# A change to a kernel

A Trainium2 kernel in raw Bass. Each change is traced through the code before it is run; then its result is given, and at the end why.

## The inputs

The reference program's inputs, by name, type and shape:

~~~text
x: float32 [128, 128, 2048]
cond_128: float32 [128, 128]
fside_S_0: float32 [128]
L0_cond_W0: float32 [128, 128]
L0_cond_b0: float32 [128]
L0_cond_W1: float32 [128, 128]
L0_cond_b1: float32 [128]
L0_cond_W2: float32 [128, 8]
L0_cond_b2: float32 [8]
L0_cond_weight: float32 [8, 128, 128, 1]
L0_cond_bias_k: float32 [8, 128]
L1_cond_weight: float32 [128, 32, 9]
L1_cond_c_weight: float32 [128, 128]
L2_cond_W0: float32 [128, 128]
L2_cond_b0: float32 [128]
L2_cond_W1: float32 [128, 128]
L2_cond_b1: float32 [128]
L2_cond_W2: float32 [128, 8]
L2_cond_b2: float32 [8]
L2_cond_weight: float32 [8, 128, 128, 1]
L2_cond_bias_k: float32 [8, 128]
L3_cond_weight: float32 [128, 32, 9]
L3_cond_c_weight: float32 [128, 128]
~~~

## The kernel

This version passes the check below.

~~~python
import concourse.bass as bass
from concourse import mybir
from contextlib import ExitStack
def build_cond_resid(nc, x, small, mix_w, mix_b, conv_w, consts, scratch, out):
    fp32 = mybir.dt.float32
    f32r = mybir.dt.float32r
    ALU = mybir.AluOpType
    ACT = mybir.ActivationFunctionType
    AX_X = mybir.AxisListType.X
    B, C, T = x.shape
    PAIRS = B // 2
    PH = 4
    G = 4
    CG = C // G
    N = T // PH
    OFF = 3
    K = mix_b.shape[0]
    SMALL = small.shape[1]
    NL = 4
    Q = 4
    QW = C * C // Q
    QB = QW // N
    HALO = N + 2
    HIGH, LOW = 0, 1
    LOADS = 3
    CHUNKS = 4
    ctx = ExitStack()
    with ctx:
        def sb(name, shape, dt=fp32):
            return ctx.enter_context(nc.sbuf_tensor(name, shape, dt))
        def sem(name):
            return ctx.enter_context(nc.semaphore(name))
        x_t = sb("x_t", [128, 2, T])
        pw = sb("pw", [128, 2, 2, PH, N], f32r)
        cv = sb("cv", [128, 2, 2, G, HALO], f32r)
        chan = sb("chan", [128, 2, PH, N])
        chan_out = sb("chan_out", [128, PH, 2, N])
        ph_in = {1: sb("ph_in1", [128, G, 2, N]), 3: sb("ph_in3", [128, G, 2, N])}
        out_t = sb("out_t", [128, 2, T])
        m_raw = {l: sb(f"m_raw{l}", [128, 2, C]) for l in (0, 2)}
        m_parts = {l: sb(f"m_parts{l}", [128, 2, 2, C], f32r) for l in (0, 2)}
        bias = [sb(f"bias{l}", [128, 2, G]) for l in range(NL)]
        conv_parts = {l: sb(f"conv_parts{l}", [128, 2, G, OFF, 128], f32r) for l in (1, 3)}
        bias_table = sb("bias_table", [128, B, NL * G])
        ps = ctx.enter_context(nc.psum_tensor("ps", [128, 8, N], fp32))
        conv_raw = sb("conv_raw", [128, G * OFF * 128])
        consts_sb = sb("consts_sb", [128, 134])
        ident = consts_sb[:, 0:128]
        w_low = consts_sb[:, 128:129]
        a_low = consts_sb[:, 129:130]
        in_quarter = consts_sb[:, 130:134]
        def flat(tile, pattern):
            return tile[:].rearrange(f"lane {pattern} -> lane ({pattern})")
        mix_raw = [flat(out_t, "s t"), flat(ph_in[3], "g s n")]
        mix_high = flat(pw, "s r p n")[:, 0:QW]
        mix_parts = flat(cv, "s r g n")[:, 0:QW]
        room_r = flat(cv, "s r g n")[:, QW:]
        room = flat(chan, "s p n")
        CHAN_OUT, PH_IN1, OUT_T, CHAN, PH_IN3 = range(5)
        stage = [flat(chan_out, "p s n"), flat(ph_in[1], "g s n"), flat(out_t, "s t"), room, flat(ph_in[3], "g s n")]
        SLOT = (CHAN_OUT, PH_IN1, CHAN, OUT_T, CHAN, PH_IN3, OUT_T, PH_IN3)
        taken = {"room": 0, "room_r": 0}
        def part_of(name, shape):
            width = 1
            for n in shape[1:]:
                width *= n
            first = taken[name]
            taken[name] += width
            view = (room if name == "room" else room_r)[0:shape[0], first:first + width]
            names = "abcd"[:len(shape) - 1]
            return view if len(shape) == 2 else view.rearrange(
                f"p ({' '.join(names)}) -> p {' '.join(names)}", **dict(zip(names, shape[1:])))
        emb_sb = part_of("room", [128, B])
        mlp_w_sb = part_of("room", [128, 4, 128])
        ctx_w_sb = part_of("room", [128, 2, G, 128])
        mlp_b_sb = part_of("room", [128, 4])
        w2_sb = part_of("room", [128, 2, K])
        b2_sb = part_of("room", [128, 2, K])
        side_sb = part_of("room", [128, G])
        assert taken["room"] == SMALL
        mix_b_sb = part_of("room", [K, 2, 128])
        hidden0 = part_of("room", [128, 2, B])
        hidden1 = part_of("room", [128, 2, B])
        att_rep = part_of("room", [128, 2, 128])
        att_t = part_of("room", [128, 2, B])
        att_high = part_of("room_r", [128, 2, B])
        att_parts = part_of("room_r", [128, 2, B])
        att_q = part_of("room_r", [128, 2, Q, B])
        logits = sb("logits", [128, 2, K])
        expo = sb("expo", [128, 2, K])
        top, neg_max, total, inv = (sb(n, [128, 2]) for n in ("top", "neg_max", "total", "inv"))
        small_in = sem("small_in")
        mix_in = [sem(f"mix_in{l}") for l in range(2)]
        conv_in = sem("conv_in")
        hid0_mm, ctx_mm, hid1_mm = sem("hid0_mm"), sem("ctx_mm"), sem("hid1_mm")
        logit_mm, att_t_mm, mix_b_mm = sem("logit_mm"), sem("att_t_mm"), sem("mix_b_mm")
        agg_mm = sem("agg_mm")
        hid0_set, hid1_set, expo_set = sem("hid0_set"), sem("hid1_set"), sem("expo_set")
        mix_high_set, conv_high_set = sem("mix_high_set"), sem("conv_high_set")
        agg_act = sem("agg_act")
        dve_chain = sem("dve_chain")
        logits_set, ctx_read, att_set = sem("logits_set"), sem("ctx_read"), sem("att_set")
        att_t_set, att_q_set, mix_b_read = sem("att_t_set"), sem("att_q_set"), sem("mix_b_read")
        mix_set, conv_ident_set, conv_set = sem("mix_set"), sem("conv_ident_set"), sem("conv_set")
        agg_dve = sem("agg_dve")
        agg_set = sem("agg_set")
        zeros_set = sem("zeros_set")
        stored = [sem(f"stored{s}") for s in range(len(stage))]
        x_in = [sem(f"x_in{s}") for s in range(2)]
        m_in = {l: sem(f"m_in{l}") for l in (0, 2)}
        ph_moved = {l: [sem(f"ph_moved{l}_{g}") for g in range(G)] for l in (1, 3)}
        out_done = [sem(f"out_done{s}") for s in range(2)]
        mm = [sem(f"mm{l}") for l in range(NL)]
        evac = {l: sem(f"evac{l}") for l in (0, 2)}
        back_act = {l: sem(f"back_act{l}") for l in (1, 3)}
        back_dve = {l: sem(f"back_dve{l}") for l in (1, 3)}
        high_set = [[sem(f"high_set{l}_{s}") for s in range(2)] for l in range(NL)]
        low_dve = {l: sem(f"low_dve{l}") for l in (1, 3)}
        low_pool = [sem(f"low_pool{l}") for l in range(NL)]
        m_high_set = {l: sem(f"m_high_set{l}") for l in (0, 2)}
        m_set = {l: sem(f"m_set{l}") for l in (0, 2)}
        bias_set = [sem(f"bias_set{l}") for l in range(NL)]
        BACK_ACT = {1: (0, 2), 3: (0,)}
        BACK_DVE = {1: (1, 3), 3: (1, 2, 3)}
        LOW_DVE = {1: (1, 2, 3), 3: (0, 1, 2)}
        LOW_POOL = {1: (0,), 3: (3,)}
        def nth(j, s, k, mine=(0, 1, 2, 3)):
            return len(mine) * (2 * j + s) + mine.index(k) + 1
        def steps(engine, step):
            for i in range(3):
                step(i, False)
            with engine.Fori(3, PAIRS - 2) as i:
                step(i, True)
            for i in range(PAIRS - 2, PAIRS + 2):
                step(i, False)
        def has(i, inner, lag):
            return inner or 0 <= i - lag < PAIRS
        def bias_col(layer, s, g, p0=0, p1=128):
            return bias[layer][p0:p1, s, g:g + 1]
        def uses(n):
            return SLOT[:n].count(SLOT[n])
        block = ctx.enter_context(nc.Block())
        @block.sync
        def _(sp):
            sp.dma_start(room[:, 0:SMALL], small).then_inc(small_in, 16)
            sp.dma_start(consts_sb[:], consts).then_inc(small_in, 16)
            sp.dma_start(mix_b_sb, mix_b).then_inc(small_in, 16)
            sp.dma_start(mix_raw[0], mix_w[0]).then_inc(mix_in[0], 16)
            sp.dma_start(conv_raw[:], conv_w[0]).then_inc(conv_in, 16)
            sp.dma_start(mix_raw[1], mix_w[1]).then_inc(mix_in[1], 16)
            def store_quarter(n):
                sp.wait_ge(agg_set, n + 1)
                sp.dma_start(scratch[n // Q][:, n % Q * QW:(n % Q + 1) * QW], stage[SLOT[n]]).then_inc(stored[SLOT[n]], 16)
            def load_matrices(l, j):
                sp.dma_start(m_raw[l][:], scratch[l // 2][bass.ds(2 * j, 2)].rearrange("s (i o) -> i s o", i=C)).then_inc(m_in[l], 16)
            def load_x(j, s):
                sp.dma_start(x_t[:, s, :], x[2 * j + s]).then_inc(x_in[s], 16)
            for s in range(2):
                load_x(0, s)
            for n in range(Q):
                store_quarter(n)
            for n in range(Q):
                sp.wait_ge(stored[SLOT[n]], 16 * (uses(n) + 1))
            load_matrices(0, 0)
            for n in (4, 5):
                store_quarter(n)
            def to_phases(layer, j):
                for g in range(G):
                    for p in range(PH):
                        if g == 0:
                            sp.wait_ge(evac[layer - 1], nth(j, 1, p))
                        sp.dma_start(ph_in[layer][CG * p:CG * (p + 1), g], chan_out[CG * g:CG * (g + 1), p]).then_inc(ph_moved[layer][g], 16)
            def wait_parts(layer, j):
                sp.wait_ge(low_pool[layer], nth(j, 1, LOW_POOL[layer][-1], LOW_POOL[layer]))
                sp.wait_ge(low_dve[layer], nth(j, 1, LOW_DVE[layer][-1], LOW_DVE[layer]))
            def store_out(j, s):
                sp.wait_ge(back_act[3], nth(j, s, BACK_ACT[3][-1], BACK_ACT[3]))
                sp.wait_ge(back_dve[3], nth(j, s, BACK_DVE[3][-1], BACK_DVE[3]))
                sp.dma_start(out[2 * j + s], out_t[:, s, :]).then_inc(out_done[s], 16)
            def step(i, inner):
                if has(i, inner, 0):
                    if inner or i >= 1:
                        wait_parts(1, i - 1)
                    to_phases(1, i)
                if not inner and i == 0:
                    step(-1, False)
                    sp.wait_ge(conv_set, 1)
                    sp.dma_start(conv_raw[:], conv_w[1]).then_inc(conv_in, 16)
                    for n in (6, 7):
                        store_quarter(n)
                    for n in range(Q, 2 * Q):
                        sp.wait_ge(stored[SLOT[n]], 16 * (uses(n) + 1))
                    load_matrices(2, 0)
                if has(i, inner, 2):
                    store_out(i - 2, 0)
                    store_out(i - 2, 1)
                if has(i, inner, 1):
                    if has(i, inner, 2):
                        wait_parts(3, i - 2)
                    to_phases(3, i - 1)
                if inner or 1 <= i < PAIRS:
                    sp.wait_ge(m_set[2], i)
                    load_matrices(2, i)
                if inner or -1 <= i < PAIRS - 2:
                    sp.wait_ge(m_set[0], i + 2)
                    load_matrices(0, i + 2)
                    for s in range(2):
                        sp.wait_ge(low_pool[0], nth(i + 1, s, PH - 1))
                        load_x(i + 2, s)
            steps(sp, step)
            for s in range(2):
                sp.wait_ge(out_done[s], 16 * PAIRS)
        @block.tensor
        def _(pe):
            pe.wait_ge(small_in, 16 * LOADS)
            for l in range(2):
                nc.tensor.matmul(ps[:, l, 0:B], mlp_w_sb[:, 2 * l, :], emb_sb, start=True, stop=True).then_inc(hid0_mm, 1)
            for l in range(2):
                for g in range(G):
                    last = nc.tensor.matmul(ps[:, 2 + l, g * B:(g + 1) * B], ctx_w_sb[:, l, g, :], emb_sb, start=True, stop=True)
                last.then_inc(ctx_mm, 1)
            for l in range(2):
                pe.wait_ge(hid0_set, l + 1)
                nc.tensor.matmul(ps[:, 4 + l, 0:B], mlp_w_sb[:, 2 * l + 1, :], hidden0[:, l, :], start=True, stop=True).then_inc(hid1_mm, 1)
            for l in range(2):
                pe.wait_ge(hid1_set, l + 1)
                nc.tensor.matmul(ps[:, 6 + l, 0:K], hidden1[:, l, :], w2_sb[:, l, :], start=True, stop=True).then_inc(logit_mm, 1)
            for l in range(2):
                pe.wait_ge(att_set, l + 1)
                nc.tensor.matmul(ps[:, l, 0:B], att_rep[:, l, :], ident, start=True, stop=True).then_inc(att_t_mm, 1)
            for l in range(2):
                pe.wait_ge(att_t_set, l + 1)
                nc.tensor.matmul(ps[:, 4 + l, 0:B], mix_b_sb[:, l, :], att_t[0:K, l, :], start=True, stop=True).then_inc(mix_b_mm, 1)
            pe.wait_ge(att_q_set, 1)
            pe.wait_ge(ctx_read, 2)
            pe.wait_ge(mix_b_read, 2)
            def mixed_out(n):
                return lambda m: pe.wait_ge((agg_act, agg_dve)[m % 2], n * (QB // 2) + m // 2 + 1)
            def mix_quarter(n, wait_bank):
                for m in range(QB):
                    if m % (QB // CHUNKS) == 0:
                        pe.wait_ge(mix_set, n // Q * CHUNKS + m // (QB // CHUNKS) + 1)
                    wait_bank(m)
                    nc.tensor.matmul(ps[:, m, :], att_q[:, n // Q, n % Q, :], mix_parts[:, m * N:(m + 1) * N],
                                     start=True, stop=True).then_inc(agg_mm, 1)
            def free(k):
                pass
            for n in range(2 * Q - 1):
                mix_quarter(n, mixed_out(n - 1) if n else free)
            def pointwise(layer, j, s, wait_bank):
                for p in range(PH):
                    pe.wait_ge(low_pool[layer], nth(j, s, p))
                    wait_bank(p)
                    for n, (m, a) in enumerate(((HIGH, HIGH), (HIGH, LOW), (LOW, HIGH))):
                        last = nc.tensor.matmul(ps[:, p, :], m_parts[layer][:, m, s, :], pw[:, s, a, p, :],
                                                start=(n == 0), stop=(n == 2))
                    last.then_inc(mm[layer], 1)
            def convolution(layer, j, s, wait_bank):
                passes = [(w, a, o) for o in range(OFF) for w, a in ((HIGH, HIGH), (HIGH, LOW), (LOW, HIGH))]
                for g in range(G):
                    if g in LOW_DVE[layer]:
                        pe.wait_ge(low_dve[layer], nth(j, s, g, LOW_DVE[layer]))
                    else:
                        pe.wait_ge(low_pool[layer], nth(j, s, g, LOW_POOL[layer]))
                    wait_bank(g)
                    for n, (w, a, o) in enumerate(passes):
                        last = nc.tensor.matmul(ps[:, 4 + g, :], conv_parts[layer][:, w, g, o, :], cv[:, s, a, g, o:o + N],
                                                start=(n == 0), stop=(n == len(passes) - 1))
                    last.then_inc(mm[layer], 1)
            def evacuated(layer, j, s):
                return lambda p: pe.wait_ge(evac[layer], nth(j, s, p))
            def taken_back(layer, j, s):
                def wait(g):
                    if g in BACK_ACT[layer]:
                        pe.wait_ge(back_act[layer], nth(j, s, g, BACK_ACT[layer]))
                    else:
                        pe.wait_ge(back_dve[layer], nth(j, s, g, BACK_DVE[layer]))
                return wait
            def step(i, inner):
                now, last, before = has(i, inner, 0), has(i, inner, 1), has(i, inner, 2)
                if now:
                    pe.wait_ge(m_set[0], i + 1)
                    pointwise(0, i, 0, evacuated(2, i - 2, 1) if before else evacuated(0, i - 1, 1) if i else mixed_out(2 * Q - 2))
                if not inner and i == 2:
                    pe.wait_ge(conv_set, 2)
                if before:
                    convolution(3, i - 2, 0, taken_back(1, i - 1, 1) if last else taken_back(3, i - 3, 1))
                if now:
                    pointwise(0, i, 1, evacuated(0, i, 0))
                if not inner and i == 0:
                    last_mixed, evac_0 = mixed_out(2 * Q - 2), evacuated(0, 0, 1)
                    mix_quarter(2 * Q - 1, lambda m: (evac_0 if m < PH else last_mixed)(m))
                    pe.wait_ge(conv_set, 1)
                    pe.wait_ge(zeros_set, 1)
                    for m in range(QB):
                        mixed_out(2 * Q - 1)(m)
                if before:
                    convolution(3, i - 2, 1, taken_back(3, i - 2, 0))
                if last:
                    pe.wait_ge(m_set[2], i)
                    pointwise(2, i - 1, 0, evacuated(0, i, 1) if now else evacuated(2, i - 2, 1))
                if now:
                    convolution(1, i, 0, taken_back(3, i - 2, 1) if before else taken_back(1, i - 1, 1) if i else free)
                if last:
                    pointwise(2, i - 1, 1, evacuated(2, i - 1, 0))
                if now:
                    convolution(1, i, 1, taken_back(1, i, 0))
            steps(pe, step)
        @block.scalar
        def _(act):
            act.wait_ge(small_in, 16 * LOADS)
            for l in range(2):
                act.wait_ge(hid0_mm, l + 1)
                nc.scalar.activation(hidden0[:, l, :], ps[:, l, 0:B], ACT.Gelu, bias=mlp_b_sb[:, 2 * l:2 * l + 1]).then_inc(hid0_set, 1)
            for l in range(2):
                act.wait_ge(hid1_mm, l + 1)
                nc.scalar.activation(hidden1[:, l, :], ps[:, 4 + l, 0:B], ACT.Gelu,
                                     bias=mlp_b_sb[:, 2 * l + 1:2 * l + 2]).then_inc(hid1_set, 1)
            for l in range(2):
                act.wait_ge(logits_set, l + 1)
                nc.scalar.activation(expo[:, l, :], logits[:, l, :], ACT.Exp, bias=neg_max[:, l:l + 1],
                                     accum_out=total[:, l:l + 1]).then_inc(expo_set, 1)
            def table(layer, g):
                return bias_table[:, :, layer * G + g]
            def mix_high_part(l):
                act.wait_ge(mix_in[l], 16)
                if l:
                    act.wait_ge(mix_set, CHUNKS)
                nc.scalar.copy(mix_high, mix_raw[l]).then_inc(mix_high_set, 1)
            def conv_high_part(l):
                act.wait_ge(conv_ident_set, l + 1)
                nc.scalar.copy(conv_parts[2 * l + 1][:, HIGH].rearrange("p g o m -> p (g o m)"), conv_raw[:]).then_inc(conv_high_set, 1)
            def copy_quarter(n):
                if uses(n):
                    act.wait_ge(stored[SLOT[n]], 16 * uses(n))
                for m in range(0, QB, 2):
                    act.wait_ge(agg_mm, n * QB + m + 1)
                    nc.scalar.copy(stage[SLOT[n]][:, m * N:(m + 1) * N], ps[:, m, :]).then_inc(agg_act, 1)
            mix_high_part(0)
            for l in range(2):
                act.wait_ge(mix_b_mm, l + 1)
                for g in range(G):
                    last = nc.scalar.copy(table(2 * l, g), ps[:, 4 + l, 0:B])
                last.then_inc(mix_b_read, 1)
            copy_quarter(0)
            conv_high_part(0)
            copy_quarter(1)
            mix_high_part(1)
            copy_quarter(2)
            copy_quarter(3)
            copy_quarter(4)
            copy_quarter(5)
            copy_quarter(6)
            def wait_moved(layer, j):
                for g in range(G):
                    act.wait_ge(ph_moved[layer][g], 16 * PH * (j + 1))
            def evacuate(layer, j, s):
                if s == 0:
                    act.wait_ge(bias_set[layer], j + 1)
                for p in range(PH):
                    act.wait_ge(mm[layer], nth(j, s, p))
                    nc.scalar.activation(chan_out[:, p, s, :], ps[:, p, :], ACT.Identity,
                                         bias=bias_col(layer, s, 0)).then_inc(evac[layer], 1)
            def back(layer, j, s, g, dst):
                act.wait_ge(mm[layer], nth(j, s, g))
                for p in range(PH):
                    last = nc.scalar.activation(dst[CG * g:CG * (g + 1), p, :], ps[CG * p:CG * (p + 1), 4 + g, :],
                                                ACT.Identity, bias=bias_col(layer, s, g, CG * p, CG * (p + 1)))
                last.then_inc(back_act[layer], 1)
            def conv_high(layer, j, s, g, user):
                act.wait_ge(ph_moved[layer][g], 16 * PH * (j + 1))
                if user is not None:
                    act.wait_ge(mm[user[0]], nth(user[1], s, g))
                nc.scalar.copy(cv[:, s, HIGH, g, 1:N + 1], ph_in[layer][:, g, s, :]).then_inc(high_set[layer][s], 1)
            def matrix_high(layer, j):
                act.wait_ge(m_in[layer], 16 * (j + 1))
                nc.scalar.copy(m_parts[layer][:, HIGH], m_raw[layer][:]).then_inc(m_high_set[layer], 1)
            def step(i, inner):
                out_v = out_t[:].rearrange("c s (n p) -> c s p n", p=PH)
                now, last, before = has(i, inner, 0), has(i, inner, 1), has(i, inner, 2)
                def evac0(s):
                    if now:
                        if s == 0:
                            if before:
                                wait_moved(3, i - 2)
                            elif i == 1:
                                wait_moved(1, 0)
                            else:
                                act.wait_ge(stored[CHAN_OUT], 16)
                        evacuate(0, i, s)
                def evac2(s):
                    if last:
                        if s == 0:
                            if now:
                                wait_moved(1, i)
                            else:
                                wait_moved(3, i - 2)
                        evacuate(2, i - 1, s)
                def back3(s, g):
                    if before:
                        if g == BACK_ACT[3][0]:
                            if s == 0:
                                act.wait_ge(bias_set[3], i - 1)
                                if not inner and i == 2:
                                    act.wait_ge(stored[OUT_T], 32)
                            if inner or i > 2:
                                act.wait_ge(out_done[s], 16 * (i - 2))
                        back(3, i - 2, s, g, out_v[:, s])
                def back1(s, g):
                    if now:
                        if s == 0 and g == BACK_ACT[1][0]:
                            act.wait_ge(bias_set[1], i + 1)
                            if not inner and i == 0:
                                act.wait_ge(stored[CHAN], 32)
                        back(1, i, s, g, chan[:, s])
                def chan_high(s, phases):
                    if last:
                        if phases[0] == 0:
                            act.wait_ge(back_act[1], nth(i - 1, s, BACK_ACT[1][-1], BACK_ACT[1]))
                            act.wait_ge(back_dve[1], nth(i - 1, s, BACK_DVE[1][-1], BACK_DVE[1]))
                            if now:
                                act.wait_ge(mm[0], nth(i, s, PH - 1))
                            elif before:
                                act.wait_ge(mm[2], nth(i - 2, s, PH - 1))
                        for p in phases:
                            nc.scalar.copy(pw[:, s, HIGH, p, :], chan[:, s, p, :]).then_inc(high_set[2][s], 1)
                def high1(s, g):
                    if now:
                        conv_high(1, i, s, g, (3, i - 2) if before else (1, i - 1) if i else None)
                def high3(s, g, lag=2):
                    if has(i, inner, lag):
                        j = i - lag
                        conv_high(3, j, s, g, (1, j + 1) if inner or j + 1 < PAIRS else (3, j - 1))
                high3(0, 1)
                chan_high(0, (0, 1))
                high3(0, 2)
                chan_high(0, (2, 3))
                high3(0, 3)
                evac0(0)
                high3(1, 0)
                high3(1, 1)
                back3(0, 0)
                evac0(1)
                if not inner and i == 0:
                    copy_quarter(2 * Q - 1)
                    conv_high_part(1)
                high3(1, 2)
                high3(1, 3)
                if last:
                    matrix_high(2, i - 1)
                back3(1, 0)
                chan_high(1, range(PH))
                high1(0, 0)
                high1(1, 0)
                high1(0, 1)
                high1(1, 1)
                if inner or i + 1 < PAIRS:
                    if i >= 0:
                        act.wait_ge(mm[0], nth(i, 1, PH - 1))
                    matrix_high(0, i + 1)
                high1(0, 2)
                high1(1, 2)
                high1(0, 3)
                back1(0, 0)
                high1(1, 3)
                evac2(0)
                back1(0, 2)
                evac2(1)
                back1(1, 0)
                high3(0, 0, lag=1)
                back1(1, 2)
            step(-1, False)
            steps(act, step)
        @block.vector
        def _(dve):
            chained = [0]
            def chain(ins):
                chained[0] += 1
                ins.then_inc(dve_chain, 1)
                dve.wait_ge(dve_chain, chained[0])
            def table(layer, g):
                return bias_table[:, :, layer * G + g]
            dve.wait_ge(small_in, 16 * LOADS)
            conv_raw_v = conv_raw[:].rearrange("p (g o m) -> p g o m", g=G, o=OFF)
            def conv_identity(l):
                dve.wait_ge(conv_in, 16 * (l + 1))
                for g in range(G):
                    last = nc.vector.tensor_tensor(conv_raw_v[:, g, 1, :], conv_raw_v[:, g, 1, :], ident, ALU.add)
                last.then_inc(conv_ident_set, 1)
            for l in range(2):
                dve.wait_ge(ctx_mm, l + 1)
                for g in range(G):
                    last = nc.vector.tensor_scalar(table(2 * l + 1, g), ps[:, 2 + l, g * B:(g + 1) * B], side_sb[:, g:g + 1], None, ALU.add)
                last.then_inc(ctx_read, 1)
            for l in range(2):
                dve.wait_ge(logit_mm, l + 1)
                chain(nc.vector.tensor_tensor(logits[:, l, :], ps[:, 6 + l, 0:K], b2_sb[:, l, :], ALU.add))
                chain(nc.vector.reduce_max(top[:, l:l + 1], logits[:, l, :], AX_X))
                nc.vector.tensor_scalar(neg_max[:, l:l + 1], top[:, l:l + 1], -1.0, None, ALU.mult).then_inc(logits_set, 1)
            for l in range(2):
                dve.wait_ge(expo_set, l + 1)
                chain(nc.vector.reciprocal(inv[:, l:l + 1], total[:, l:l + 1]))
                chain(nc.vector.tensor_scalar(att_rep[:, l, 0:K], expo[:, l, :], inv[:, l:l + 1], None, ALU.mult))
                width = K
                while width < 128:
                    ins = nc.vector.tensor_copy(att_rep[:, l, width:2 * width], att_rep[:, l, 0:width])
                    width *= 2
                    if width < 128:
                        chain(ins)
                ins.then_inc(att_set, 1)
            for l in range(2):
                dve.wait_ge(att_t_mm, l + 1)
                nc.vector.tensor_copy(att_t[:, l, :], ps[:, l, 0:B]).then_inc(att_t_set, 1)
            dve.wait_ge(att_t_set, 2)
            chain(nc.vector.tensor_copy(att_high, att_t))
            chain(nc.vector.scalar_tensor_tensor(out=att_parts, in0=att_high.bitcast(fp32), scalar=a_low, in1=att_t,
                                                 op0=ALU.mult, op1=ALU.add))
            for q in range(Q):
                last = nc.vector.tensor_scalar(att_q[:, :, q, :], att_parts.bitcast(fp32), in_quarter[:, q:q + 1], None, ALU.mult)
            last.then_inc(att_q_set, 1)
            def mixing_parts(l):
                dve.wait_ge(mix_high_set, l + 1)
                for c in range(CHUNKS):
                    if l:
                        dve.wait_ge(agg_mm, (Q - 1) * QB + (c + 1) * (QB // CHUNKS))
                    chunk = slice(c * (QW // CHUNKS), (c + 1) * (QW // CHUNKS))
                    nc.vector.scalar_tensor_tensor(out=mix_parts[:, chunk], in0=mix_high[:, chunk].bitcast(fp32), scalar=w_low,
                                                   in1=mix_raw[l][:, chunk], op0=ALU.mult, op1=ALU.add).then_inc(mix_set, 1)
            def conv_low_part(l):
                dve.wait_ge(conv_high_set, l + 1)
                parts = conv_parts[2 * l + 1]
                nc.vector.tensor_tensor(parts[:, LOW].rearrange("p g o m -> p (g o m)"), conv_raw[:],
                                        parts[:, HIGH].bitcast(fp32).rearrange("p g o m -> p (g o m)"),
                                        ALU.subtract).then_inc(conv_set, 1)
            def copy_quarter(n):
                if uses(n):
                    dve.wait_ge(stored[SLOT[n]], 16 * uses(n))
                for m in range(1, QB, 2):
                    dve.wait_ge(agg_mm, n * QB + m + 1)
                    nc.vector.tensor_copy(stage[SLOT[n]][:, m * N:(m + 1) * N], ps[:, m, :]).then_inc(agg_dve, 1)
                dve.wait_ge(agg_act, (n + 1) * (QB // 2))
                dve.wait_ge(agg_dve, (n + 1) * (QB // 2))
                first = n % Q * (C // Q)
                diagonal = stage[SLOT[n]][:, first:first + (C + 1) * (C // Q - 1) + 1:C + 1]
                nc.vector.tensor_scalar(diagonal, diagonal, 1.0, None, ALU.add).then_inc(agg_set, 1)
            def zeros_beside_phases():
                dve.wait_ge(agg_mm, 2 * Q * QB)
                for s in range(2):
                    last = nc.vector.memset(cv[:, s, :, :, 0:HALO:HALO - 1].bitcast(fp32), 0.0)
                last.then_inc(zeros_set, 1)
            def back(layer, j, s, g, dst):
                dve.wait_ge(mm[layer], nth(j, s, g))
                for p in range(PH):
                    last = nc.vector.tensor_scalar(dst[CG * g:CG * (g + 1), p, :], ps[CG * p:CG * (p + 1), 4 + g, :],
                                                   bias_col(layer, s, g, CG * p, CG * (p + 1)), None, ALU.add)
                last.then_inc(back_dve[layer], 1)
            def conv_low(layer, j, s, g):
                dve.wait_ge(high_set[layer][s], 4 * j + g + 1)
                nc.vector.tensor_tensor(cv[:, s, LOW, g, 1:N + 1], ph_in[layer][:, g, s, :],
                                        cv[:, s, HIGH, g, 1:N + 1].bitcast(fp32), ALU.subtract).then_inc(low_dve[layer], 1)
            def x_high(j, s, last_mm):
                dve.wait_ge(x_in[s], 16 * (j + 1))
                if last_mm is not None:
                    dve.wait_ge(mm[last_mm[0]], nth(last_mm[1], s, PH - 1))
                xv = x_t[:].rearrange("c s (n p) -> c s p n", p=PH)
                for p in range(PH):
                    nc.vector.tensor_copy(pw[:, s, HIGH, p, :], xv[:, s, p, :]).then_inc(high_set[0][s], 1)
            def step(i, inner):
                out_v = out_t[:].rearrange("c s (n p) -> c s p n", p=PH)
                now, last, before = has(i, inner, 0), has(i, inner, 1), has(i, inner, 2)
                def back3(s, g):
                    if before:
                        if g == BACK_DVE[3][0]:
                            if s == 0:
                                dve.wait_ge(bias_set[3], i - 1)
                                if not inner and i == 2:
                                    dve.wait_ge(stored[OUT_T], 32)
                            if inner or i > 2:
                                dve.wait_ge(out_done[s], 16 * (i - 2))
                        back(3, i - 2, s, g, out_v[:, s])
                def back1(s, g):
                    if now:
                        if s == 0 and g == BACK_DVE[1][0]:
                            dve.wait_ge(bias_set[1], i + 1)
                            if not inner and i == 0:
                                dve.wait_ge(stored[CHAN], 32)
                        back(1, i, s, g, chan[:, s])
                def low1(s, g):
                    if now:
                        conv_low(1, i, s, g)
                def low3(s, g, lag=2):
                    if has(i, inner, lag):
                        conv_low(3, i - lag, s, g)
                def x_parts(s):
                    if inner or i + 1 < PAIRS:
                        x_high(i + 1, s, (2, i - 1) if last else (0, i) if i >= 0 else None)
                if not inner and i == 0:
                    copy_quarter(2 * Q - 1)
                    zeros_beside_phases()
                    conv_identity(1)
                    conv_low_part(1)
                low3(0, 1)
                low3(0, 2)
                back3(0, 1)
                low3(1, 0)
                back3(0, 2)
                low3(1, 1)
                low3(1, 2)
                back3(0, 3)
                back3(1, 1)
                back3(1, 2)
                low1(0, 1)
                low1(0, 2)
                back3(1, 3)
                low1(0, 3)
                low1(1, 1)
                low1(1, 2)
                low1(1, 3)
                back1(0, 1)
                x_parts(0)
                back1(0, 3)
                x_parts(1)
                back1(1, 1)
                low3(0, 0, lag=1)
                back1(1, 3)
            mixing_parts(0)
            copy_quarter(0)
            conv_identity(0)
            copy_quarter(1)
            conv_low_part(0)
            copy_quarter(2)
            copy_quarter(3)
            mixing_parts(1)
            dve.wait_ge(mix_set, 2 * CHUNKS)
            step(-1, False)
            copy_quarter(4)
            copy_quarter(5)
            copy_quarter(6)
            steps(dve, step)
        @block.gpsimd
        def _(pool):
            pool.wait_ge(mix_b_read, 2)
            def set_bias(layer, j, first):
                if not first:
                    if layer % 2:
                        pool.wait_ge(back_act[layer], nth(j - 1, 1, BACK_ACT[layer][-1], BACK_ACT[layer]))
                        pool.wait_ge(back_dve[layer], nth(j - 1, 1, BACK_DVE[layer][-1], BACK_DVE[layer]))
                    else:
                        pool.wait_ge(evac[layer], nth(j - 1, 1, PH - 1))
                nc.gpsimd.tensor_copy(bias[layer][:], bias_table[:, bass.ds(2 * j, 2), layer * G:(layer + 1) * G]).then_inc(bias_set[layer], 1)
            def matrix_low(layer, j):
                pool.wait_ge(m_high_set[layer], j + 1)
                nc.gpsimd.tensor_tensor(m_parts[layer][:, LOW], m_raw[layer][:], m_parts[layer][:, HIGH].bitcast(fp32),
                                        ALU.subtract).then_inc(m_set[layer], 1)
            def pointwise_low(layer, j, s, src, phases=range(PH)):
                for p in phases:
                    pool.wait_ge(high_set[layer][s], 4 * j + p + 1)
                    nc.gpsimd.tensor_tensor(pw[:, s, LOW, p, :], src[:, p, :], pw[:, s, HIGH, p, :].bitcast(fp32),
                                            ALU.subtract).then_inc(low_pool[layer], 1)
            def conv_low(layer, j, s):
                for g in LOW_POOL[layer]:
                    pool.wait_ge(high_set[layer][s], 4 * j + g + 1)
                    nc.gpsimd.tensor_tensor(cv[:, s, LOW, g, 1:N + 1], ph_in[layer][:, g, s, :],
                                            cv[:, s, HIGH, g, 1:N + 1].bitcast(fp32), ALU.subtract).then_inc(low_pool[layer], 1)
            def step(i, inner):
                xv = x_t[:].rearrange("c s (n p) -> c s p n", p=PH)
                now, last, before = has(i, inner, 0), has(i, inner, 1), has(i, inner, 2)
                if before:
                    conv_low(3, i - 2, 0)
                if last:
                    set_bias(2, i - 1, not inner and i == 1)
                    pointwise_low(2, i - 1, 0, chan[:, 0])
                if before:
                    conv_low(3, i - 2, 1)
                if now:
                    set_bias(1, i, not inner and i == 0)
                if last:
                    matrix_low(2, i - 1)
                    pointwise_low(2, i - 1, 1, chan[:, 1], (0, 1))
                if now:
                    conv_low(1, i, 0)
                if last:
                    pointwise_low(2, i - 1, 1, chan[:, 1], (2, 3))
                if now:
                    conv_low(1, i, 1)
                if inner or i + 1 < PAIRS:
                    matrix_low(0, i + 1)
                if last:
                    set_bias(3, i - 1, not inner and i == 1)
                if inner or i + 1 < PAIRS:
                    pointwise_low(0, i + 1, 0, xv[:, 0])
                    set_bias(0, i + 1, False)
                    pointwise_low(0, i + 1, 1, xv[:, 1])
            xv = x_t[:].rearrange("c s (n p) -> c s p n", p=PH)
            pointwise_low(0, 0, 0, xv[:, 0])
            matrix_low(0, 0)
            set_bias(0, 0, True)
            pointwise_low(0, 0, 1, xv[:, 1])
            steps(pool, step)
def kernel(x, cond_128, fside_S_0, **weights):
    import numpy as np
    import concourse.bacc as bacc
    from concourse.bass_utils import run_bass_kernel_spmd
    dense, conv = ("L0_cond_", "L2_cond_"), ("L1_cond_", "L3_cond_")
    w = {name: np.asarray(a) for name, a in weights.items()}
    x, cond, side = np.asarray(x), np.asarray(cond_128), np.asarray(fside_S_0)
    B, C, T = x.shape
    K = w["L0_cond_bias_k"].shape[0]
    G, PH, OFF, Q = 4, 4, 3, 4
    CG = C // G
    TAPS = w["L1_cond_weight"].shape[2]
    HALF = TAPS // 2
    def by_phases(a):
        a = a.reshape(*a.shape[:-1], G, 1, CG)
        return np.broadcast_to(a, (*a.shape[:-2], PH, CG)).reshape(*a.shape[:-2], PH * CG)
    def toeplitz(taps):
        t = np.zeros((PH, CG, G, OFF, PH, CG), taps.dtype)
        v = taps.reshape(G, CG, CG, TAPS)
        for p_in in range(PH):
            for o in range(OFF):
                for p_out in range(PH):
                    tap = PH * (o - 1) + p_in - p_out + HALF
                    if 0 <= tap < TAPS:
                        t[p_in, :, :, o, p_out, :] = v[:, :, :, tap].transpose(2, 0, 1)
        return t.reshape(PH * CG, G * OFF * PH * CG)
    part = np.arange(128)
    copy = part % 32 // K
    consts = np.zeros((128, 134), np.float32)
    consts[:, 0:128] = np.eye(128)
    consts[:, 128] = np.where(copy >= 2, -1, 0)
    consts[:, 129] = -(copy % 2)
    consts[:, 130:134] = part[:, None] // 32 == np.arange(Q)
    def mixing(a):
        a = a[..., 0].transpose(0, 2, 1).reshape(K, Q, 1, C * C // Q).transpose(1, 2, 0, 3)
        return np.broadcast_to(a, (Q, 32 // K, K, C * C // Q)).reshape(128, C * C // Q)
    small = [
        cond.T,
        np.stack([w[p + n] for p in dense for n in ("W0", "W1")], axis=1),
        np.stack([by_phases(w[p + "c_weight"].T) for p in conv], axis=1),
        np.stack([w[p + n] for p in dense for n in ("b0", "b1")], axis=1),
        np.stack([w[p + "W2"] for p in dense], axis=1),
        np.broadcast_to(np.stack([w[p + "b2"] for p in dense]), (128, 2, K)),
        by_phases(side).T,
    ]
    arrays = {
        "x": x,
        "small": np.concatenate([a.reshape(128, -1) for a in small], axis=1),
        "mix_w": np.stack([mixing(w[p + "weight"]) for p in dense]),
        "mix_b": np.stack([w[p + "bias_k"] for p in dense], axis=1),
        "conv_w": np.stack([toeplitz(w[p + "weight"]) for p in conv]),
        "consts": consts,
    }
    arrays = {name: np.ascontiguousarray(a) for name, a in arrays.items()}
    nc = bacc.Bacc("TRN2", target_bir_lowering=False, num_devices=1)
    aps = {name: nc.dram_tensor(name, a.shape, mybir.dt.from_np(a.dtype), kind="ExternalInput").ap()
           for name, a in arrays.items()}
    scratch = nc.dram_tensor("mixed", (2, B, C * C), mybir.dt.float32, kind="Internal").ap()
    out = nc.dram_tensor("out", (B, C, T), mybir.dt.float32, kind="ExternalOutput").ap()
    build_cond_resid(nc, scratch=scratch, out=out, **aps)
    r = run_bass_kernel_spmd(nc, [arrays], core_ids=[0])
    return r.results[0]["out"]
~~~

## The check

Each version is built for the chip and then run in the instruction-level simulator with its race detector on. The run must end, and the outputs must be finite and agree with the reference within bounds. A version can fail by a data race, a semaphore race, a deadlock, NaN or inf, wrong values, a read of memory that it has not written, or a refusal by the build. The simulator fills memory that was never written with NaN and refuses most reads of bytes that still belong to an earlier tile.

## Change 1, to the kernel above

~~~diff
--- before.py
+++ after.py
@@ -443,7 +443,6 @@
                 evac0(1)
                 if not inner and i == 0:
                     copy_quarter(2 * Q - 1)
-                    conv_high_part(1)
                 high3(1, 2)
                 high3(1, 3)
                 if last:
@@ -469,6 +468,8 @@
                 back1(1, 0)
                 high3(0, 0, lag=1)
                 back1(1, 2)
+                if not inner and i == 0:
+                    conv_high_part(1)
             step(-1, False)
             steps(act, step)
         @block.vector
@@ -597,8 +598,6 @@
                 if not inner and i == 0:
                     copy_quarter(2 * Q - 1)
                     zeros_beside_phases()
-                    conv_identity(1)
-                    conv_low_part(1)
                 low3(0, 1)
                 low3(0, 2)
                 back3(0, 1)
@@ -623,6 +622,9 @@
                 back1(1, 1)
                 low3(0, 0, lag=1)
                 back1(1, 3)
+                if not inner and i == 0:
+                    conv_identity(1)
+                    conv_low_part(1)
             mixing_parts(0)
             copy_quarter(0)
             conv_identity(0)
~~~

### Trace

1. Hunks in order.
   - Scalar, step: `conv_high_part(1)` leaves the place after `copy_quarter(2 * Q - 1)` at i == 0. It waits `conv_ident_set` ≥ 2, reads `conv_raw`, writes `conv_parts[3][:, HIGH]`, and increments `conv_high_set`.
   - Scalar, step end: the same call comes after `back1(1, 2)`, guarded by `not inner and i == 0`.
   - Vector, step: `conv_identity(1)` (waits `conv_in` ≥ 32, writes `conv_raw`, increments `conv_ident_set`) and `conv_low_part(1)` (waits `conv_high_set` ≥ 2, writes `conv_parts[3][:, LOW]`, increments `conv_set`) leave the place after `zeros_beside_phases()`.
   - Vector, step end: both come after `back1(1, 3)`.

2. Who needs `conv_set` ≥ 2? Only tensor: `if not inner and i == 2: pe.wait_ge(conv_set, 2)`, before the first `convolution(3, 0, 0, ...)`. The vector queue reaches its moved calls at the end of step 0, ahead of anything in step 2. Count: `conv_low_part(0)` gives 1, `conv_low_part(1)` gives 2. The threshold is unchanged.

3. Does a wait on the new path need something later? Vector at the end of step 0 needs `conv_in` 32. Sync at i == 0 runs `to_phases(1, 0)`, `step(-1)`, waits `conv_set` ≥ 1, then issues `conv_raw[:] <- conv_w[1]`. `to_phases(1, 0)` needs `evac[0]` up to nth(0,1,p) = 5..8, from scalar `evac0(0)`, `evac0(1)` in step 0. `step(-1)` waits `m_set[0]` ≥ 1 for `load_matrices(0, 1)`, then `low_pool[0]` nth(0,s,3) = 4 and 8 before `load_x(1, s)`, all from gpsimd's prologue. So the load does not depend on the moved instructions.

4. After it, sync does `store_quarter(6)` and `store_quarter(7)`, needing `agg_set` 7 and 8. Quarter 7 is copied by scalar after `evac0(1)` and by vector at the start of step 0; both precede the moved calls. Good: the old vector `conv_identity(1)` followed that copy too.

5. Cross-engine at the end of step 0. Scalar: `back1(1, 0)`, `high3(0, 0, lag=1)` (has(0,False,1) is false, so nothing), `back1(1, 2)`, then wait `conv_ident_set` ≥ 2. Vector: `back1(1, 1)`, `back1(1, 3)`, then `conv_identity(1)`, then wait `conv_high_set` ≥ 2. Vector increments `conv_ident_set` before waiting on scalar, so there is no cycle unless either queue's step 0 needs the other's moved work.

6. Do step 0 bodies wait on anything removed? Scalar `back1(0, 0)` waits `bias_set[1]` ≥ 1 and `stored[CHAN]` ≥ 32. CHAN is slots 2 and 4, both stored before the `conv_set` wait on sync. `mm[1]` from `convolution(1, 0, 0)` needs `low_dve[1]` from `low1` and `low_pool[1]`. `low1(0, 1)` now comes earlier relative to the conv work and waits `high_set[1][0]` ≥ 2 from scalar `high1(0, 1)`, which waits `ph_moved[1][1]` ≥ 64. All lie on the unmoved chain. Tensor's i == 0 waits include `conv_set` ≥ 1, `zeros_set` ≥ 1 and the last mixed_out; none is `conv_set` ≥ 2.

7. Vector `x_parts(0)` at step 0 waits `x_in[0]` ≥ 32 and `mm[0]` nth(0,0,3) = 4; x(1) was loaded in sync's `step(-1)`. Scalar `matrix_high(0, 1)` waits `m_in[0]` ≥ 32, issued there also. No link to `conv_high_set`.

8. Is `conv_raw` overwritten or read wrongly? The sync load waits `conv_set` ≥ 1, set by `conv_low_part(0)`, the last reader of layer 1's data, which itself follows scalar's `conv_high_set`. There is no third load. `conv_parts[3]` is its own tensor, and `convolution(3, ...)` reads it after the tensor wait.

9. Does the moved work close some order relied on elsewhere? Formerly vector's wait on `conv_high_set` 2 ordered it behind scalar's `copy_quarter(7)`. `back1` on vector writes `chan` and waits `stored[CHAN]` 32 itself. `low1` writes `cv` LOW, columns 1..N, partly where `mix_parts` lived. Are quarter 7's matmuls finished reading `mix_parts`? Vector's `zeros_beside_phases()` waits `agg_mm` ≥ 2·Q·QB first, and it remains ahead.
   Scalar's `high1(0, 0)` writes `cv` HIGH with user None; its own `copy_quarter(7)` waits `agg_mm` only to 7·QB + QB - 1, the even m.

10. Is the last odd matmul then unordered against scalar `high1(0, 0)`? Previously scalar waited `conv_ident_set` ≥ 2, which vector signalled after `agg_mm` ≥ 2·Q·QB; that supplied the order. Now scalar's remaining waits before `high1(0, 0)` include the `agg_mm` value above, and `ph_moved[1][0]` ≥ 64. That DMA follows `evac[0]` 5..8, all scalar increments, and quarter 7's matmuls come after those on tensor.

11. `high1` writes `cv[:, 0, HIGH, 0, 1:N+1]`. `mix_parts` is `flat(cv)[:, 0:QW]`, beginning at that spot. The last matmul, m = QB-1, reads columns (QB-1)·N to QW, far from group 0 of s = 0. With C = 128, QW = 4096; the 16 groups of HALO give 16(N+2), of which `mix_parts` covers the first QB·N. For QB·N = 4096 and `room_r` needing 12·B more, say N = 512 and QB = 8: the last chunk spans 3584..4095, and group 6 (s 0, LOW, g 2) spans 3084..3597, group 7 3598..4111. These are LOW groups 2 and 3 of s = 0.

12. With that N, LOW groups 2 and 3 are written by vector after its own `agg_mm` wait. Scalar's HIGH s = 0 writes cover groups 0..3, columns 0..2055, matmuls m ≤ 4, completed under `agg_mm` for m = 6. HIGH s = 1 starts at 8·514 = 4112, past QW. That holds for N = 512; N = 256 gives 16·258 = 4128, with QB = 16 the last chunk 3840..4095 falls in group 14 or 15 (s = 1, LOW). Also vector or pool: LOW group 0 is pool's, ordered through `high_set` and at lower columns. So no HIGH write meets the last matmul.

13. `chan_high` and `pw` writes: `mix_high` lives in `pw`, last read by `mixing_parts(1)`, unmoved. The race detector sees `conv_parts[3]` and `conv_raw` ordered by the moved semaphores. No new operand or allocation arises.

14. Forecast: the version should pass. The riskiest access is scalar's `high1(0, 0)` over `mix_parts` bytes without the former `conv_ident_set` wait; scalar's own `agg_mm` wait in `copy_quarter(7)` covers the chunks it overlaps.

Verdict before the run: it passes the check (chance of passing: 84 in 100).

### Result

The version failed with a data race.

~~~text
RaceCondition: Single-core race (core 0)
WRITE(cv) without proper synchronization with prior op READ(cv) which is PE instruction #106, but this WRITE is only synchronized with PE instructions through #105.
Prior Instruction I-755 :  PE Matmult wait:S[agg_dve]>=28 out=[dt.float32@ps_set+3584:[[4096, 128], [1, 512]]] in=[dt.float32r@cv_set+3584:[[8224, 128], [1, 512]], dt.float32r@cv_set+5504:[[8224, 128], [1, 128]]] start_tensor_calc=True stop_tensor_calc=True tile_size=(128, 128) tile_position=(0, 0)  update:S[agg_mm]++1
Current Instruction I-2526 : ACT TensorCopy wait:S[ph_moved1_2]>=64 out=[dt.float32r@cv_set+5141:[[8224, 128], [1, 512]]] in=[dt.float32@ph_in1_set+2560:[[4096, 128], [1, 512]]]  update:S[high_set1_1]++1
~~~

## Trying a fix

The message sets quarter 7's last matmul (I-755, bank 7) against scalar's `high1(1, 2)` (I-2526). The matmul reads `mix_parts` at 3584..4095 and `att_q[:, 1, 3, :]` at 5504..5631. The write starts at 4112 + 2·514 + 1 = 5141 and ends at 5652, so it covers that `att_q` slice. Step 12 compared HIGH writes only with `mix_parts`. Scalar's `copy_quarter(7)` waits `agg_mm` only to 63. Removing `conv_high_part(1)` from its old place removed the wait on `conv_ident_set`, which vector raised only after `agg_mm` ≥ 64. A repair can give scalar that order before its `cv` writes. One wait directly after `copy_quarter(2 * Q - 1)` covers every `high1`, and Pool's low parts through `high_set`; vector already has its own.

~~~diff
--- before.py
+++ after.py
@@ -444,4 +444,5 @@
                 if not inner and i == 0:
                     copy_quarter(2 * Q - 1)
+                    act.wait_ge(agg_mm, 2 * Q * QB)
                 high3(1, 2)
                 high3(1, 3)
~~~

`agg_mm` totals 2·Q·QB = 64, so the wait covers the last matmul and its `att_q` read before any HIGH write. That matmul's own wait is for `agg_dve` ≥ 28, from quarter 6; neither it nor the waits ahead of it on tensor, `evac[0]` 5..8 from scalar's `evac0(1)` included, need anything after scalar's new wait, so no cycle arises. The moved conv calls stay at the end of step 0. The remaining risk is another order that the old handshake supplied; the `chan`, `pw` and PSUM accesses keep their own waits. Chance of passing: 93 in 100.

The patched version passed the check.

The run confirms that ordering scalar's `high1` writes after `agg_mm` ≥ 64 removes the race and that the added wait does not deadlock; the patched version was not run on a chip. The patch cures the fault and keeps both moves. It gives up scalar's freedom to run `high1(0, 0)` to `high1(0, 2)` before the last mixing matmul completes. A wait directly before `high1(1, 2)` would also order the reported write.

## Why change 1 failed

Counts 63 and 64 differ by exactly the matmul at stake, because, as the PSUM page of the Trainium skill states, an increment attached to an engine instruction fires when that instruction completes. Scalar's `ph_moved` waits do not help: those moves follow `evac[0]`, whose matmuls tensor issues before quarter 7. Before the change the conv handshake gave the order. The code thus allows a chip to load overwritten weights; not run.

The trace in hindsight. Step 12 drew a wrong conclusion from a true sentence: "HIGH s = 1 starts at 8·514 = 4112, past QW." It treated the end of `mix_parts` as the end of what the last matmul reads. Only the moving operand was checked. The same matmul names `att_q[:, n // Q, n % Q, :]` as its stationary operand, and `att_q = part_of("room_r", ...)` sits in `cv` beyond `QW`.

Steps 9 and 10 had asked the right question and found the right missing order. Step 11 even noted that `room_r` needs 12·B more columns, then dropped them. Placing the three `room_r` parts with B = 128 fills 4096..5631, and s = 1 HIGH groups 0, 1 and 2 begin inside that range.

Step 12's conclusion that no HIGH write meets the last matmul is therefore false, and step 14 is false with it: the riskiest write was `high1(1, 2)`, not `high1(0, 0)`, and scalar's `agg_mm` wait in `copy_quarter(7)` does not cover it.

To carry over. When moving a call takes a wait away from in front of later writes, recheck those writes against every access that the wait ordered before them and that no other wait covers. Count all operands of each such instruction, both inputs of a matmul included, with every view aliased onto the buffer placed by column.
